# A change to a kernel

A Trainium2 kernel in raw Bass. Each change is traced through the code before it is run; then its result is given, and at the end why.

## The inputs

From the reference program:

~~~python
kernel_name = 'mk_xattn_seq_d2_seqx_r4_6e86c1'
~~~

The reference program's inputs, by name, type and shape:

~~~text
x: float32 [8, 256, 256]
ctx_1024: float32 [8, 256, 256]
mask_Bx1xSxS2_bk0: bool [8, 1, 256, 256]
mask_Bx1xSxS2_bf1: bool [8, 1, 256, 256]
mask_BxSxS2_ik1: int32 [8, 256, 256]
L0_xattn_sWq: float32 [256, 256]
L0_xattn_sbq: float32 [256]
L0_xattn_sWk: float32 [256, 256]
L0_xattn_sbk: float32 [256]
L0_xattn_sWv: float32 [256, 256]
L0_xattn_sbv: float32 [256]
L0_xattn_sWo: float32 [256, 256]
L0_xattn_sbo: float32 [256]
L0_xattn_cWq: float32 [256, 256]
L0_xattn_cbq: float32 [256]
L0_xattn_cWk: float32 [256, 256]
L0_xattn_cbk: float32 [256]
L0_xattn_cWv: float32 [256, 256]
L0_xattn_cbv: float32 [256]
L0_xattn_cWo: float32 [256, 256]
L0_xattn_cbo: float32 [256]
L0_xattn_W1: float32 [256, 1024]
L0_xattn_b1: float32 [1024]
L0_xattn_W2: float32 [1024, 256]
L0_xattn_b2: float32 [256]
L1_xattn_W_Q: float32 [256, 256]
L1_xattn_W_K: float32 [256, 256]
L1_xattn_W_V: float32 [256, 256]
L1_xattn_W_O: float32 [256, 256]
L1_xattn_gamma: float32 [256]
L1_xattn_beta: float32 [256]
~~~

## The kernel

This version passes the check below. Parts that the changes do not touch are left out, as marked.

~~~python
from contextlib import ExitStack
import numpy as np
import concourse.bass as bass
from concourse import mybir
P = 128
BATCH, TOKENS, WIDTH, HEADS, HIDDEN = 8, 256, 256, 16, 1024
HEAD = WIDTH // HEADS
STAGES = 3
UNITS = STAGES * BATCH
HALVES = WIDTH // P
PAIRS = HEADS // 2
PARTS = 3
HALF_ROWS = PARTS * HEAD
STACK_ROWS = 2 * HALF_ROWS
MAX_ROWS = STACK_ROWS + 4
BLOCKS = 2
BLOCK_PAIRS = PAIRS // BLOCKS
BLOCK_SLOTS = HEADS // BLOCKS
STACK_COPIES = 16 * 2 * PARTS
GROUPS = 4
LAG = 14
FIRST_T = HEADS - LAG
# ... lines 23 to 34 stand in the diff
BLOCKED = -2.0 ** 100
ALL_BLOCKED = TOKENS * BLOCKED
HUGE = 3.0e38
EPS = 1e-5
NEWTON = 3
NEWTON_OPS = 4 * NEWTON
F32 = mybir.dt.float32
F32R = mybir.dt.float32r
BF16 = mybir.dt.bfloat16
# ... lines 44 to 48 left out
class Unit:
    def __init__(self, n, n_min, p):
        self.n, self.p = n, p
        self.u = n * 2 + p
        self.u_min = 2 * n_min + p
        self.stage = self.u_min // BATCH
        self.valid = 0 <= self.u_min < UNITS
        self.batch = self.u - BATCH * self.stage
def reached(eng, sem, unit, per, count, back=0):
    least = per * (unit.u_min - back) + count
    if unit.u_min - back >= 0 and least > 0:
        eng.wait_ge(sem, unit.u * per + (count - per * back))
def landed(eng, sem, unit, per, back=0, count=None):
    if unit.u_min - 2 * back >= 0:
# ... lines 63 to 68 stand in the diff
STAGED = (2, 1, -2)
def steps():
    def work(i):
        out = []
        for par in range(2):
            for ahead in AHEAD:
                u = 2 * i + par + ahead
                has_stage = ahead in STAGED and 0 <= u < UNITS
                out.append((u // BATCH if has_stage else 0 <= u < UNITS, u >= 2))
        return out
    runs = []
    for i in range(-1, UNITS // 2 + 1):
# ... lines 81 to 85 left out
def run_steps(eng, body, before=None):
    for run, (first, end) in enumerate(steps()):
        if before and run in before:
# ... lines 89 to 108 left out
def build(nc, t):
    ctx = ExitStack()
    with ctx:
        def sb(name, shape, dt=F32):
            return ctx.enter_context(nc.sbuf_tensor(name, shape, dt))
        def sem(name):
            return ctx.enter_context(nc.semaphore(name))
        def sem2(name):
            return [sem(f"{name}{p}") for p in range(2)]
# ... lines 118 to 120 left out
        wo = [sb(f"wo{s}", [P, HALVES, WIDTH]) for s in range(STAGES)]
# ... lines 122 to 125 left out
        zero_col = sb("zero_col", [P, HALVES])
        b1 = sb("b1", [P, HIDDEN // P])
        b2 = sb("b2", [P, HALVES])
        gamma = sb("gamma", [P, WIDTH])
        beta = sb("beta", [P, WIDTH])
        ident = sb("ident", [P, P])
# ... lines 132 to 143 left out
        bias = two("bias", [P, HALVES, TOKENS], BF16)
# ... lines 145 to 159 left out
        sums = sb("sums", [P, GROUPS, TOKENS])
        rcp = sb("rcp", [P, HALVES, HEADS])
        res = two("res", [P, HALVES, TOKENS])
        hid = sb("hid", [P, HIDDEN // P, TOKENS])
        ctx_tok = hid[:, 0:HALVES]
        ctx_feat = hid[:, HALVES:2 * HALVES]
        stats = sb("stats", [P, HALVES, 6])
        aggr = sb("aggr", [P, HALVES, 2])
        var_eps = sb("var_eps", [P, HALVES])
        guess_bits = sb("guess_bits", [P, HALVES], I32)
        rstd = sb("rstd", [P, 2, HALVES])
        newton = sb("newton", [P, 3, HALVES])
        def bank(name):
            return ctx.enter_context(nc.psum_tensor(name, [P, 512], F32))
        ps_a = bank("ps_a")
        ps_s = [bank(f"ps_s{i}") for i in range(2)]
        ps_t = [bank(f"ps_t{i}") for i in range(2)]
        ps_o = bank("ps_o")
        ps_d = [bank(f"ps_d{i}") for i in range(2)]
        x_wait = nc.dram_tensor("x_wait", [UNITS, WIDTH, TOKENS], F32).ap()
        first_in = {c: sem(f"first_in_{c}") for c in "qkv"}
        cols_in, ident_in, signs_in, wo_in, sign_in, sign_set = (
            sem("cols_in"), sem("ident_in"), sem("signs_in"), sem("wo_in"), sem("sign_in"), sem("sign_set"))
        only_in, table_set = sem("only_in"), sem("table_set")
        late_in, last_in, ffn_in = sem("late_in"), sem("last_in"), sem("ffn_in")
        w_hi, w_lo_first, w_lo_late, x_hi, x_lo = sem("w_hi"), sem("w_lo_first"), sem("w_lo_late"), sem("x_hi"), sem("x_lo")
        const_set, ident_set, k_cols_set = sem("const_set"), sem("ident_set"), sem("k_cols_set")
        in_ready, mask_ready = sem2("in_ready"), sem2("mask_ready")
        stack_ready = [sem2(f"stack_ready_{j}_") for j in range(BLOCKS)]
        m_ready = [sem2(f"m_ready_{j}_") for j in range(BLOCKS)]
        res_ready, stored = sem2("res_ready"), sem2("stored")
        count_mm, q_mm, k_mm, v_mm = sem("count_mm"), sem("q_mm"), sem("k_mm"), sem("v_mm")
        m_turned, s_mm, t_mm, pv_mm = sem("m_turned"), sem("s_mm"), sem("t_mm"), sem("pv_mm")
        sums_turned, ctx_turned, o_mm = sem("sums_turned"), sem("ctx_turned"), sem("o_mm")
        hid_mm, ffn_mm = sem("hid_mm"), sem("ffn_mm")
        bias_set, bias_a_set, some_set, handed = sem("bias_set"), sem("bias_a_set"), sem("some_set"), sem("handed")
        q_out, k_out, v_out = sem("q_out"), sem("k_out"), sem("v_out")
        q_hi, k_hi, q_lo, k_lo, k_first_set = sem("q_hi"), sem("k_hi"), sem("q_lo"), sem("k_lo"), sem("k_first_set")
# ... lines 198 to 205 stand in the diff
        LATE = 3 + 2 + 2 + 2
        def col(stage, which):
            if stage == 2:
                return zero_col
            return cols[:, stage, "qkvo".index(which)]
        def landing(s, c):
            if s == 0:
                return probs[:, 0, "qkv".index(c)].rearrange("p (t e) -> p t e", t=HALVES)
            if s == 1:
                i = "qkv".index(c)
                return w1[:].rearrange("p t (n e) -> p (t n) e", e=WIDTH)[:, HALVES * i:HALVES * (i + 1)]
            return wo[0][:] if c == "k" else w_land[:]
# ... lines 218 to 221 left out
        def _(sp):
            def load(e):
                reached(sp, x_lo, e, 2, 2, back=1)
                apart(sp, sp_passed)
                x_in = t["x"][e.batch] if e.stage == 0 else x_wait[e.u]
# ... lines 227 to 229 left out
                if e.stage == 0:
                    for t_ in range(HALVES):
                        sp.dma_start(xq[:, t_], x_in[t_ * P:(t_ + 1) * P]).then_inc(in_ready[e.p], 16)
                else:
                    sp.dma_start(xq[:], feat(x_in)).then_inc(in_ready[e.p], 16)
                    sp.dma_start(xkv[:], feat(t["ctx"][e.batch])).then_inc(in_ready[e.p], 16)
# ... lines 236 to 243 left out
            def copy_stacks(a, j):
                reached(sp, t_mm, a, HEADS, BLOCK_SLOTS * (j + 1), back=2)
                apart(sp, sp_passed)
                for parts, stack, part, places, done in ((q_parts, q_stack, 0, (0, 1), q_hi), (q_parts, q_stack, 1, (2,), q_lo),
                                                         (k_parts, k_second, 0, (0, 2), k_hi), (k_parts, k_second, 1, (1,), k_lo)):
                    reached(sp, done, a, 1, 1)
                    apart(sp, sp_passed)
                    for c in places:
                        sp.dma_start(stack[j][a.p][2 * HEAD * c:2 * HEAD * (c + 1)].bitcast(F32),
                                     parts[:, part, j, :].bitcast(F32)).then_inc(stack_ready[j][a.p], 16)
            def copy_max(c, j):
                reached(sp, m_out, c, BLOCKS, j + 1)
                apart(sp, sp_passed)
                reached(sp, t_mm, c, HEADS, BLOCK_SLOTS * (j + 1), back=2)
                apart(sp, sp_passed)
                sp.dma_start(q_stack[j][c.p][STACK_ROWS:MAX_ROWS].bitcast(F32),
                             m_rows[:].bitcast(F32)).then_inc(m_ready[j][c.p], 16)
            def load_res(d):
                landed(sp, stored, d, 16, back=1)
                apart(sp, sp_passed)
# ... lines 264 to 272 stand in the diff
                    reached(sp, d_done, d, 1, 1)
                    apart(sp, sp_passed)
                    sp.dma_start(feat(x_wait[d.u + BATCH]), res[d.p][:]
                                 ).then_inc(stored[d.p], 16)
# ... lines 277 to 284 stand in the diff
                if a.valid:
                    copy_stacks(a, 0)
                if b.valid:
                    copy_max(b, 0)
                if a.valid:
                    copy_stacks(a, 1)
                if d.valid:
                    store(d)
            load(Unit(0, 0, 0))
            load_mask(Unit(0, 0, 0))
            sp.dma_start(cols[:], t["cols"]).then_inc(cols_in, 16)
# ... lines 296 to 301 stand in the diff
            def count_blocked(a, d):
                reached(pe, bias_a_set, a, 1, 1)
                reached(pe, k_out, a, HALVES, HALVES, back=1)
                if d.valid:
                    reached(pe, sums_out, d, BLOCKS, BLOCKS)
                for k in range(HALVES):
                    last = mm(ps_o[:, TOKENS:2 * TOKENS], ones[:], bias_a[:, k, :], start=(k == 0), stop=(k == HALVES - 1))
                last.then_inc(count_mm, 1)
            passes = [(k, left, right) for left, right in ((0, 0), (0, 1), (1, 0)) for k in range(HALVES)]
            def project(to, stationary, moving, done, m):
                for i, (k, left, right) in enumerate(passes):
                    last = mm(to[:, m * TOKENS:(m + 1) * TOKENS], stationary[:, left, k, m * P:(m + 1) * P],
                              moving[:, right, k, :], start=(i == 0), stop=(i == len(passes) - 1))
                if m == HALVES - 1:
                    last.then_inc(done, 1)
            def weights_ready(a, c):
                if a.u_min % BATCH == 0:
                    pe.wait_ge(w_lo_late if a.stage else w_lo_first, 3 * max(a.stage - 1, 0) + "qkv".index(c) + 1)
# ... lines 320 to 338 left out
            def scores(b, slot):
# ... lines 340 to 347 left out
                for q in range(HALVES):
                    last = mm(ps_s[slot % 2][:, q * TOKENS:(q + 1) * TOKENS],
# ... lines 350 to 352 left out
                last.then_inc(s_mm, 1)
            def turn_max(c, j, a):
                reached(pe, max_lo, c, BLOCKS, j + 1)
                to = ps_o if j else ps_a
# ... lines 357 to 367 left out
                for q in range(HALVES):
                    last = nc.tensor.transpose(to[0:4 * BLOCK_PAIRS, q * P:(q + 1) * P],
                                               mx_parts[:, q].bitcast(F32).rearrange("p h c r -> p (h c r)"), ident[:])
                last.then_inc(m_turned, 1)
            def scores_less_max(c, slot):
                j = block_of(slot)
                if slot == 0:
                    if c.u_min == 0:
# ... lines 376 to 378 left out
                if slot % BLOCK_SLOTS == 0:
                    landed(pe, m_ready[j], c, 16)
                reached(pe, exp_done, c, HEADS, slot - 1)
                if slot < 1:
                    reached(pe, exp_done, c, HEADS, HEADS + slot - 1, back=1)
                if not second(slot):
                    mm(ps_t[slot % 2][:], ident16[:], bias_c[c.p][:].rearrange("p t q -> p (t q)"), start=True, stop=False,
                       skip_group_check=True)
                k_stack = (k_second if second(slot) else k_first)[j][c.p]
                for k in range(HALVES):
                    last = mm(ps_t[slot % 2][:, k * TOKENS:(k + 1) * TOKENS],
                              k_stack[0:MAX_ROWS, pair_of(slot), k * P:(k + 1) * P],
# ... lines 391 to 412 stand in the diff
                    reached(pe, d_done, d, 1, 1, back=1)
                for g in range(GROUPS):
                    last = nc.tensor.transpose(ps_d[q][:, g * P:(g + 1) * P], sums[:, g, q * P:(q + 1) * P], ident[:])
                last.then_inc(sums_turned, 1)
            def turn_ctx(d):
                reached(pe, normed, d, 2, 2)
                for f in range(HALVES):
                    for q in range(HALVES):
                        last = nc.tensor.transpose(ps_d[0][:, f * TOKENS + q * P:f * TOKENS + (q + 1) * P],
                                                   ctx_tok[:, q, f * P:(f + 1) * P], ident[:])
                last.then_inc(ctx_turned, 1)
            def project_out(d, m):
                if m == 0:
                    reached(pe, ctx_out, d, HALVES, HALVES)
                w_out = wo[d.stage]
                if d.stage < 2:
                    for k in range(HALVES):
                        last = mm(ps_d[1][:, m * TOKENS:(m + 1) * TOKENS], w_out[:, k, m * P:(m + 1) * P],
                                  ctx_feat[:, k, :], start=(k == 0), stop=(k == HALVES - 1))
                else:
# ... lines 433 to 437 left out
                    for k in range(HALVES):
                        last = mm(ps_d[1][:, m * WIDTH + k * P:m * WIDTH + (k + 1) * P],
                                  res[d.p][:, k, m * P:(m + 1) * P], ident[:], start=False,
                                  stop=(k == HALVES - 1), skip_group_check=True)
                if m == HALVES - 1:
                    last.then_inc(o_mm, 1)
            def hidden(d, m2):
                if m2 == 0 and d.u_min == BATCH:
                    pe.wait_ge(ffn_in, 32)
                if m2 == 0:
                    pe.wait_ge(y_set, (d.batch + 1) * 2)
                elif m2 > 1:
                    pe.wait_ge(relu_done, d.batch * 8 + 2 * (m2 - 1))
                for m in range(2):
                    for k in range(HALVES):
                        o = (2 * m2 + m) * P
                        last = mm(ps_d[m2 % 2][:, m * TOKENS:(m + 1) * TOKENS], w1[:, k, o:o + P],
                                  res[d.p][:, k, :], start=(k == 0), stop=(k == HALVES - 1))
                last.then_inc(hid_mm, 1)
            def ffn_out(d, piece):
                m, part = divmod(piece, 2)
                if piece == 0:
                    pe.wait_ge(relu_done, (d.batch + 1) * 8)
                for k in range(4 * part, 4 * part + 4):
                    last = mm(ps_d[m][:, 0:TOKENS], w2[:, k, m * P:(m + 1) * P],
# ... lines 463 to 470 stand in the diff
                        count_blocked(a, d)
                    for j, of in ((0, b), (1, c)):
                        if of.valid and k == AT["pe_turn_max"][j]:
                            turn_max(of, j, a)
                    for q in range(HALVES):
                        if d.valid and k == AT["pe_turn_sums"][q]:
                            turn_sums(d, q)
                    for m in range(HALVES):
                        if a.valid and k == AT["pe_q"][m]:
                            project_q(a, m)
                    for m in range(HALVES):
                        if a.valid and k == AT["pe_k"][m]:
                            project_k(a, m)
                    for m in range(HALVES):
                        if a.valid and k == AT["pe_v"][m]:
                            project_v(a, m)
                    if b.valid:
                        scores(b, k)
                    if k < LAG and c.valid:
                        scores_less_max(c, k + FIRST_T)
                    if k >= LAG and b.valid:
                        scores_less_max(b, k - LAG)
# ... lines 493 to 498 stand in the diff
                    if d.valid and d.stage == 1:
                        for m2 in range(4):
                            if k == AT["pe_hidden"][m2]:
                                hidden(d, m2)
                        for piece in range(4):
                            if k == AT["pe_ffn_out"][piece]:
                                ffn_out(d, piece)
            def all_of_late():
# ... lines 507 to 510 left out
        def _(dve):
            nc.vector.memset(zero_col[:], 0.0).then_inc(const_set, 1)
# ... lines 513 to 515 left out
            for p in range(2):
                nc.vector.memset(v_c[p][:, :, :, HEAD:32], 1.0).then_inc(const_set, 1)
# ... lines 518 to 523 left out
            def take_q(a):
# ... lines 525 to 528 left out
                for m in range(HALVES):
                    nc.vector.scalar_tensor_tensor(out=qf[:, m], in0=ps_a[:, m * TOKENS:(m + 1) * TOKENS],
                                                   scalar=col(a.stage, "q")[:, m:m + 1], in1=some[:],
                                                   op0=ALU.add, op1=ALU.mult).then_inc(q_out, 1)
            def row_max(b, slot):
# ... lines 534 to 539 left out
                if second(slot):
                    nc.vector.tensor_reduce(mx[b.p][:, :, place[0], place[1], place[2]],
                                            ps_s[slot % 2][:].rearrange("p (t q) -> p t q", t=HALVES),
                                            AXIS.X, ALU.max).then_inc(max_set, 2)
                    return
                for q in range(HALVES):
                    at = ps_s[slot % 2][:, q * TOKENS:(q + 1) * TOKENS]
                    nc.vector.tensor_tensor_reduce(at, at, bias[b.p][:, q], 1.0, -HUGE, ALU.add, ALU.max,
                                                   mx[b.p][:, q, place[0], place[1], place[2]:place[2] + 1]
                                                   ).then_inc(max_set, 1)
            def set_max_lo(c, j):
                reached(dve, max_hi, c, BLOCKS, j + 1)
                nc.vector.tensor_tensor(mx_parts[:, :, :, 1], mx[c.p][:, :, j], mx_parts[:, :, :, 0].bitcast(F32),
                                        ALU.subtract).then_inc(max_lo, 1)
            def normalise(d, q):
# ... lines 555 to 561 left out
                to = ctx_tok[:, q].rearrange("p (s r) -> p s r", r=HEAD)
                nc.vector.tensor_tensor(to, of, rcp[:, q, :, None].broadcast_to([P, HEADS, HEAD]),
                                        ALU.mult).then_inc(normed, 1)
            def residual(d):
                reached(dve, o_mm, d, 1, 1)
                landed(dve, res_ready, d, 16)
                for m in range(HALVES):
                    out = nc.vector.scalar_tensor_tensor(out=res[d.p][:, m], in0=ps_d[1][:, m * TOKENS:(m + 1) * TOKENS],
                                                         scalar=col(d.stage, "o")[:, m:m + 1], in1=res[d.p][:, m],
                                                         op0=ALU.add, op1=ALU.add)
                    if d.stage == 1:
                        out.then_inc(y_set, 1)
                    else:
                        out.then_inc(d_done if m == HALVES - 1 else d_half_done, 1)
            def ffn_residual(d, m):
                dve.wait_ge(ffn_mm, d.batch * 2 + (m + 1))
                if m == 0:
                    dve.wait_ge(y_set, (d.batch + 1) * 2)
                out = nc.vector.scalar_tensor_tensor(out=res[d.p][:, m], in0=ps_d[m][:, 0:TOKENS],
                                                     scalar=b2[:, m:m + 1], in1=res[d.p][:, m],
# ... lines 582 to 590 stand in the diff
                    nc.vector.bn_aggr(aggr[:, m], stats[:, m]).then_inc(ln_aggr, 1)
                dve.wait_ge(ln_aggr, (d.batch + 1) * 2)
                nc.vector.tensor_scalar(var_eps[:], aggr[:, :, 1], EPS, None, ALU.add).then_inc(guess, 1)
                dve.wait_ge(guess, d.batch * 3 + 1)
                nc.vector.tensor_scalar(guess_bits[:], var_eps[:].bitcast(I32), 1, None,
                                        ALU.logical_shift_right).then_inc(guess, 1)
# ... lines 597 to 622 stand in the diff
                    nc.vector.tensor_tensor(w[0][c][:, 1], landing(0, c), w[0][c][:, 0].bitcast(F32), ALU.subtract
                                            ).then_inc(w_lo_first, 1)
                dve.wait_ge(cols_in, 16)
                dve.wait_ge(const_set, CONSTS)
                nc.vector.tensor_scalar(cols[:, :, 1], cols[:, :, 1], sign[:, 0:1], None, ALU.mult
                                        ).then_inc(k_cols_set, 1)
# ... lines 629 to 634 stand in the diff
                            set_max_lo(of, j)
                    if a.valid and k == AT["dve_some"]:
                        set_some(a)
                    for q in range(HALVES):
                        if d.valid and k == AT["dve_normalise"][q]:
                            normalise(d, q)
                    if a.valid and k == AT["dve_take_q"]:
                        take_q(a)
                    if b.valid:
                        row_max(b, k)
                    if d.valid and d.stage < 2 and k == AT["dve_residual"][d.stage]:
# ... lines 646 to 654 stand in the diff
            first_parts()
            run_steps(dve, step, {4: lambda: dve.wait_ge(late_in, 16 * LATE)})
        @block.scalar
        def _(act):
            def take_k(a):
                if a.u_min == 0:
                    act.wait_ge(k_cols_set, 1)
                reached(act, k_lo, a, 1, 1, back=1)
                apart(act, act_passed)
                reached(act, k_mm, a, 1, 1)
                for m in range(HALVES):
                    nc.scalar.activation(kf[:, m], ps_o[:, m * TOKENS:(m + 1) * TOKENS], ACT.Identity,
                                         bias=col(a.stage, "k")[:, m:m + 1], scale=sign[:, 0:1]).then_inc(k_out, 1)
            def part_k(a):
                reached(act, k_out, a, HALVES, HALVES)
                copied_before(a)
                nc.scalar.copy(k_parts[:, 0], kf[:]).then_inc(k_hi, 1)
# ... lines 672 to 675 left out
            def split_x(e):
                landed(act, in_ready, e, 32)
                reached(act, v_mm, e, 1, 1, back=1)
                if e.stage == 0:
                    nc.scalar.copy(xq_parts[:, 0], xq[:]).then_inc(x_hi, 2)
                else:
                    for x, parts in ((xq, xq_parts), (xkv, xkv_parts)):
                        nc.scalar.copy(parts[:, 0], x[:]).then_inc(x_hi, 1)
            def part_q(a):
                reached(act, q_out, a, HALVES, HALVES)
                copied_before(a)
                nc.scalar.copy(q_parts[:, 0], qf[:]).then_inc(q_hi, 1)
# ... lines 688 to 693 left out
            def set_max_hi(c, j):
                reached(act, max_set, c, 2 * HEADS, 2 * BLOCK_SLOTS * (j + 1))
                reached(act, m_turned, c, BLOCKS, j)
                nc.scalar.copy(mx_parts[:, :, :, 0], mx[c.p][:, :, j]).then_inc(max_hi, 1)
            def take_max(c, j):
# ... lines 699 to 703 left out
                nc.scalar.copy(m_rows[:], (ps_o if j else ps_a)[0:4 * BLOCK_PAIRS, 0:TOKENS]).then_inc(m_out, 1)
            def take_v(b):
                reached(act, v_mm, b, 1, 1)
                reached(act, pv_mm, b, BLOCKS, BLOCKS, back=2)
                nc.scalar.copy(v_c[b.p][:, :, :, 0:HEAD], ps_a[:].rearrange("p (m s r) -> p m s r", m=HALVES, r=HEAD)
                               ).then_inc(v_out, 1)
            def exp(c, slot):
                reached(act, t_mm, c, HEADS, slot + 1)
                if slot % BLOCK_SLOTS == 0:
                    reached(act, pv_mm, c, BLOCKS, block_of(slot) + 1, back=1)
                nc.scalar.activation(probs[:, block_of(slot), slot % BLOCK_SLOTS], ps_t[slot % 2][:], ACT.Exp,
                                     scale=SCALE).then_inc(exp_done, 1)
            def take_sums(c, half):
                reached(act, pv_mm, c, BLOCKS, half + 1)
                if half == 0:
                    reached(act, sums_turned, c, HALVES, HALVES, back=1)
                nc.scalar.copy(sums[:, 2 * half:2 * half + 2],
                               ps_o[:].rearrange("p (g q) -> p g q", g=2)).then_inc(sums_out, 1)
            def take_ctx(d):
                reached(act, ctx_turned, d, 1, 1)
                reached(act, o_mm, d, 1, 1, back=1)
                for f in range(HALVES):
                    nc.scalar.activation(ctx_feat[:, f], ps_d[0][:, f * TOKENS:(f + 1) * TOKENS], ACT.Identity,
                                         bias=col(d.stage, "v")[:, f:f + 1]).then_inc(ctx_out, 1)
            def relu(d, m2):
                act.wait_ge(hid_mm, d.batch * 4 + (m2 + 1))
# ... lines 730 to 736 stand in the diff
                    for j, of in ((0, b), (1, c)):
                        if of.valid and k == AT["act_max_hi"][j]:
                            set_max_hi(of, j)
                    for j, of in ((0, b), (1, c)):
                        if of.valid and k == AT["act_take_max"][j]:
                            take_max(of, j)
                    if d.valid and k == AT["act_take_ctx"]:
                        take_ctx(d)
                    if k < LAG and c.valid:
# ... lines 746 to 748 left out
                    if b.valid and k == AT["act_take_v"]:
                        take_v(b)
                    for j, of in ((0, a), (1, b)):
                        if of.valid and k == AT["act_k_first"][j]:
                            set_k_first(of, j)
                    if a.valid and k == AT["act_part_q"]:
# ... lines 755 to 769 left out
            act.dma_start(ident[:], t["ident"]).then_inc(ident_in, 16)
            act.dma_start(wo[0][:], feat(t["wo0"])).then_inc(wo_in, 16)
            act.wait_ge(const_set, CONSTS)
            nc.scalar.activation(mx[0][:, 0, 0, 0], zero_col[:, 0:1].broadcast_to([P, BLOCK_PAIRS]), ACT.Exp).then_inc(table_set, 1)
            act.wait_ge(table_set, 1)
            for c in "qkv":
                act.wait_ge(first_in[c], 16)
                nc.scalar.copy(w[0][c][:, 0], landing(0, c)).then_inc(w_hi, 1)
            def split_stage(s, which, landed_, count):
                def split():
                    act.wait_ge(landed_, 16 * count)
                    for c in which:
                        nc.scalar.copy(w[s % 2][c][:, 0], landing(s, c)).then_inc(w_hi, 1)
                return split
            def load_ffn():
                act.wait_ge(w_lo_late, 3)
                for to, name in ((w1, "w1"), (w2, "w2")):
                    act.dma_start(to[:], feat(t[name])).then_inc(ffn_in, 16)
# ... lines 788 to 790 left out
        def _(pool):
            def lo_x(e):
                for i, (x, parts) in enumerate(((xq, xq_parts), (xkv, xkv_parts))[0:1 if e.stage == 0 else 2]):
                    reached(pool, x_hi, e, 2, 2 if e.stage == 0 else i + 1)
                    nc.gpsimd.tensor_tensor(parts[:, 1], x[:], parts[:, 0].bitcast(F32), ALU.subtract
                                            ).then_inc(x_lo, 2 if e.stage == 0 else 1)
# ... lines 797 to 806 left out
            def set_bias_a(e):
# ... lines 808 to 812 left out
                nc.gpsimd.tensor_scalar(bias_a[:], raw[:, 0], is_, BLOCKED, ALU.is_equal, ALU.mult).then_inc(bias_a_set, 1)
            def set_bias(a):
# ... lines 815 to 818 left out
                nc.gpsimd.tensor_scalar(bias[a.p][:], raw[:, 1], is_, BLOCKED, ALU.is_equal, ALU.mult).then_inc(bias_set, 1)
# ... lines 820 to 824 left out
            def rstd_of(d):
                pool.wait_ge(guess, (d.batch + 1) * 3)
                for i in range(NEWTON):
                    now, new = rstd[:, i % 2], rstd[:, (i + 1) % 2]
                    done = d.batch * NEWTON_OPS + 4 * i
                    nc.gpsimd.tensor_tensor(newton[:, 0], now, now, ALU.mult).then_inc(rstd_set, 1)
                    pool.wait_ge(rstd_set, done + 1)
                    nc.gpsimd.tensor_tensor(newton[:, 1], newton[:, 0], var_eps[:], ALU.mult).then_inc(rstd_set, 1)
                    pool.wait_ge(rstd_set, done + 2)
                    apart(pool, pool_passed)
                    nc.gpsimd.tensor_scalar(newton[:, 2], newton[:, 1], -0.5, 1.5, ALU.mult, ALU.add
                                            ).then_inc(rstd_set, 1)
                    pool.wait_ge(rstd_set, done + 3)
                    nc.gpsimd.tensor_tensor(new, newton[:, 2], now, ALU.mult).then_inc(rstd_set, 1)
                    pool.wait_ge(rstd_set, done + 4)
            def step(e, a, b, c, d):
                for k in range(HEADS):
                    if a.valid and k == AT["pool_bias"]:
                        set_bias(a)
                    if a.valid and k == AT["pool_lo_q"]:
# ... lines 845 to 851 stand in the diff
                    if e.valid and k == AT["pool_x_lo"]:
                        if e.u_min == 0:
                            lo_x(e)
                            set_bias_a(e)
                        else:
                            set_bias_a(e)
                            lo_x(e)
            nc.gpsimd.dma_start(only_first[:], t["only_first"]).then_inc(only_in, 16)
            nc.gpsimd.dma_start(res[0][0:2 * 4 * BLOCK_PAIRS, 0], t["max_sign"]).then_inc(sign_in, 16)
            def set_signs():
                pool.wait_ge(sign_in, 16)
                nc.gpsimd.tensor_copy(max_sign[:], res[0][0:2 * 4 * BLOCK_PAIRS, 0]).then_inc(sign_set, 1)
                pool.wait_ge(sign_set, 1)
                apart(pool, pool_passed)
                for p in range(2):
                    for j in range(BLOCKS):
                        for version, k_stack in enumerate((k_first, k_second)):
                            rows = slice(version * 4 * BLOCK_PAIRS, (version + 1) * 4 * BLOCK_PAIRS)
                            nc.gpsimd.dma_start(k_stack[j][p][STACK_ROWS:MAX_ROWS].bitcast(F32), max_sign[rows].bitcast(F32)
                                                ).then_inc(signs_in, 16)
            def split_stage(s, which):
                for c in which:
                    part = w[s % 2][c]
# ... lines 875 to 884 left out
            def last_kv():
                split_stage(2, "q")
                pool.wait_ge(w_lo_late, 4)
                pool.wait_ge(o_mm, BATCH)
                apart(pool, pool_passed)
                load_last("kv")
            def load_late():
                for c in "qkv":
                    nc.gpsimd.dma_start(landing(1, c), feat(t[f"w{c}1"])).then_inc(late_in, 16)
                for s in range(1, STAGES):
                    nc.gpsimd.dma_start(wo[s][:], feat(t[f"wo{s}"])).then_inc(late_in, 16)
                for to, name in ((b1, "b1"), (b2, "b2")):
                    nc.gpsimd.dma_start(to[:], t[name]).then_inc(late_in, 16)
                for to, name in ((gamma, "gamma"), (beta, "beta")):
                    nc.gpsimd.dma_start(to[:], t[name].broadcast_to([P, WIDTH])).then_inc(late_in, 16)
# ... lines 900 to 943 left out
~~~

## The check

Each version is built for the chip and then run in the instruction-level simulator with its race detector on. The run must end, and the outputs must be finite and agree with the reference within bounds. A version can fail by a data race, a semaphore race, a deadlock, NaN or inf, wrong values, a read of memory that it has not written, or a refusal by the build. The simulator fills memory that was never written with NaN and refuses most reads of bytes that still belong to an earlier tile.

## Change 1, to the kernel above

~~~diff
--- before.py
+++ after.py
@@ -23,12 +23,13 @@
 AT = {
     "pe_turn_sums": (3, 3), "dve_normalise": (3, 3), "pe_turn_ctx": 5, "act_take_ctx": 5,
     "pe_project_out": ((7, 7), (6, 6), (6, 6)), "dve_residual": (8, 7), "dve_norm": 7, "pool_rstd": 9,
-    "dve_norm_out": (11, 14, 15), "pe_hidden": (9, 10, 10, 11), "act_relu": (9, 10, 10, 11),
+    "dve_norm_out": 13, "pe_hidden": (9, 10, 10, 11), "act_relu": (9, 10, 10, 11),
     "pe_ffn_out": (12, 13, 14, 14), "dve_ffn_residual": (14, 15),
     "act_max_hi": (8, 0), "dve_max_lo": (9, 1), "pe_turn_max": (10, 3), "act_take_max": (10, 3),
     "pe_weigh": (8, 0), "act_take_sums": (9, 1),
     "pool_bias": 1, "pool_hand_over": 14, "pool_bias_t": 14, "pe_count": 3, "dve_some": 3,
     "pe_q": (4, 4), "dve_take_q": 4, "act_part_q": 5, "pool_lo_q": 6, "pe_k": (5, 5), "act_take_k": 6, "act_part_k": (7, 6, 6), "pool_lo_k": 8,
+    "pe_last_sums": 10, "dve_last_normalise": 10, "pe_last_ctx": 12, "pe_last_weigh": 12, "pe_last_residual": 13,
     "act_k_first": (13, 4), "pe_v": (12, 13), "act_take_v": 1, "act_x_hi": 14, "pool_x_lo": 14,
 }
 SCALE = HEAD ** -0.5
@@ -63,6 +64,8 @@
         eng.wait_ge(sem[unit.p], (unit.n - back) * per + (per if count is None else count))
 def previous(unit):
     return Unit(unit.n - (1 - unit.p), (unit.u_min - 1) // 2, 1 - unit.p)
+def is_last(unit):
+    return unit.u_min == UNITS - 1
 def apart(eng, sem):
     eng.sem_inc(sem, 1)
 AHEAD = (2, 1, 0, -1, -2)
@@ -198,8 +201,11 @@
         max_set, max_hi, max_lo, m_out = sem("max_set"), sem("max_hi"), sem("max_lo"), sem("m_out")
         exp_done, sums_out, ctx_out, relu_done = sem("exp_done"), sem("sums_out"), sem("ctx_out"), sem("relu_done")
         rcp_set, normed, y_set, d_half_done = sem("rcp_set"), sem("normed"), sem("y_set"), sem("d_half_done")
-        d_done, ln_stats, ln_aggr, ln_gamma, ln_out = (
-            sem("d_done"), sem("ln_stats"), sem("ln_aggr"), sem("ln_gamma"), sem("ln_out"))
+        d_done, ln_stats, ln_aggr, ln_out = (
+            sem("d_done"), sem("ln_stats"), sem("ln_aggr"), sem("ln_out"))
+        last_pv, last_sums, last_turned, last_normed = sem("last_pv"), sem("last_sums"), sem("last_turned"), sem("last_normed")
+        last_rcp, last_ctx_turned, last_ctx_out = sem("last_rcp"), sem("last_ctx_turned"), sem("last_ctx_out")
+        last_o_mm, last_newton, last_stored = sem("last_o_mm"), sem("last_newton"), sem("last_stored")
         dve_passed, act_passed, sp_passed = sem("dve_passed"), sem("act_passed"), sem("sp_passed")
         guess, rstd_set, pool_passed = sem("guess"), sem("rstd_set"), sem("pool_passed")
         CONSTS, SIGNS = 6, 4 * BLOCKS
@@ -264,9 +270,15 @@
                 x_in = t["x"][d.batch] if d.stage == 0 else x_wait[d.u]
                 sp.dma_start(res[d.p][:], feat(x_in)).then_inc(res_ready[d.p], 16)
             def store(d):
-                if d.stage == 2:
+                if is_last(d):
+                    for m in range(HALVES):
+                        sp.wait_ge(ln_out, HALVES * d.batch + m + 1)
+                        apart(sp, sp_passed)
+                        sp.dma_start(t["out"][d.batch][m * P:(m + 1) * P], res[d.p][:, m]
+                                     ).then_inc(stored[d.p] if m else last_stored, 16)
+                elif d.stage == 2:
                     eng_out = t["out"][d.batch].rearrange("(t p) e -> p t e", p=P)
-                    sp.wait_ge(ln_out, d.batch + 1)
+                    sp.wait_ge(ln_out, HALVES * (d.batch + 1))
                     apart(sp, sp_passed)
                     sp.dma_start(eng_out, res[d.p][:]).then_inc(stored[d.p], 16)
                 else:
@@ -277,8 +289,10 @@
             def step(e, a, b, c, d):
                 if c.valid:
                     copy_max(c, 1)
-                if d.valid:
+                if d.valid and not is_last(d):
                     load_res(d)
+                if c.valid and is_last(c):
+                    load_res(c)
                 if e.valid and e.u_min > 0:
                     load(e)
                     load_mask(e)
@@ -296,6 +310,7 @@
             run_steps(sp, step)
             for p in range(2):
                 sp.wait_ge(stored[p], 16 * UNITS // 2)
+            sp.wait_ge(last_stored, 16)
         @block.tensor
         def _(pe):
             mm = nc.tensor.matmul
@@ -391,22 +406,23 @@
                               q_stack[j][c.p][0:MAX_ROWS, pair_of(slot), :], start=False, stop=(k == HALVES - 1),
                               skip_group_check=True)
                 last.then_inc(t_mm, 1)
-            def weigh_values(c, j, ahead):
-                reached(pe, exp_done, c, HEADS, BLOCK_SLOTS * (j + 1))
+            def weigh_values(c, j, ahead, groups=(0, 1)):
+                reached(pe, exp_done, c, HEADS, BLOCK_SLOTS * j + 4 * (groups[-1] + 1))
                 if j == 0:
                     reached(pe, v_out, c, 1, 1)
                     reached(pe, m_out, c, BLOCKS, BLOCKS)
                     if ahead.valid:
                         reached(pe, k_out, ahead, HALVES, HALVES)
                 reached(pe, sums_out, c, BLOCKS, j)
-                for g in range(2):
+                to = ps_t[0] if groups == (1,) else ps_o
+                for g in groups:
                     for k in range(HALVES):
                         for i in range(4):
-                            last = mm(ps_o[32 * i:32 * i + 32, g * TOKENS:(g + 1) * TOKENS],
+                            last = mm(to[32 * i:32 * i + 32, g * TOKENS:(g + 1) * TOKENS],
                                       v_c[c.p][:, k, BLOCK_SLOTS * j + 4 * g + i, :],
                                       probs[:, j, 4 * g + i, k * TOKENS:(k + 1) * TOKENS],
                                       start=(k == 0), stop=(k == HALVES - 1), tile_position=(0, 32 * i))
-                last.then_inc(pv_mm, 1)
+                last.then_inc(pv_mm if groups[-1] == 1 else last_pv, 1)
             def turn_sums(d, q):
                 if q == 0:
                     reached(pe, sums_out, d, 2, 2)
@@ -463,8 +479,57 @@
                               hid[:, k, :], start=(k == 0), stop=(k == HIDDEN // P - 1))
                 if part == 1:
                     last.then_inc(ffn_mm, 1)
+            def turn_last_sums(c, groups):
+                reached(pe, max_set, c, 2 * HEADS, 2 * HEADS)
+                if groups[0] == 0:
+                    reached(pe, sums_out, c, BLOCKS, 1)
+                else:
+                    pe.wait_ge(last_sums, groups[0] - 1)
+                    pe.wait_ge(last_normed, HALVES)
+                for q in range(HALVES):
+                    for g in groups:
+                        last = nc.tensor.transpose(ps_s[q][:, g * P:(g + 1) * P], sums[:, g, q * P:(q + 1) * P], ident[:])
+                last.then_inc(last_turned, 1)
+            def turn_last_ctx(c, f):
+                pe.wait_ge(last_normed, HALVES * (f + 1))
+                reached(pe, m_out, c, BLOCKS, BLOCKS)
+                reached(pe, v_out, c, 1, 1)
+                for q in range(HALVES):
+                    last = nc.tensor.transpose(ps_a[:, f * TOKENS + q * P:f * TOKENS + (q + 1) * P],
+                                               ctx_tok[:, q, f * P:(f + 1) * P], ident[:])
+                last.then_inc(last_ctx_turned, 1)
+            def last_residual(c):
+                landed(pe, res_ready, c, 16)
+                reached(pe, ctx_out, c, HALVES, HALVES, back=1)
+                reached(pe, d_done, c, 1, 1, back=1)
+                for m in range(HALVES):
+                    for k in range(HALVES):
+                        mm(ps_d[m][:, k * P:(k + 1) * P],
+                           res[c.p][:, k, m * P:(m + 1) * P], ident[:], start=(k == 0), stop=False,
+                           skip_group_check=True)
+            def last_out(d, k):
+                pe.wait_ge(last_ctx_out, k + 1)
+                for m in range(HALVES):
+                    last = mm(ps_d[m][:, 0:WIDTH], ctx_feat[:, k, m * P:(m + 1) * P],
+                              wo[d.stage][:, k, :], start=False, stop=(k == HALVES - 1), skip_group_check=True)
+                    if k == HALVES - 1:
+                        last.then_inc(last_o_mm, 1)
+            def finish(d):
+                weigh_values(d, 1, d, (1,))
+                for g in (2, 3):
+                    turn_last_sums(d, (g,))
+                last_out(d, 0)
+                turn_last_ctx(d, 1)
+                last_out(d, 1)
             def step(e, a, b, c, d):
+                if d.valid and is_last(d):
+                    finish(d)
+                    return
                 for k in range(HEADS):
+                    if c.valid and is_last(c) and k == AT["pe_last_sums"]:
+                        turn_last_sums(c, (0, 1))
+                    if c.valid and is_last(c) and k == AT["pe_last_ctx"]:
+                        turn_last_ctx(c, 0)
                     if d.valid and k == AT["pe_turn_ctx"]:
                         turn_ctx(d)
                     if a.valid and k == AT["pe_count"]:
@@ -493,6 +558,10 @@
                     for j, of in ((0, c), (1, d)):
                         if of.valid and k == AT["pe_weigh"][j]:
                             weigh_values(of, j, a)
+                    if c.valid and is_last(c) and k == AT["pe_last_weigh"]:
+                        weigh_values(c, 1, a, (0,))
+                    if c.valid and is_last(c) and k == AT["pe_last_residual"]:
+                        last_residual(c)
                     for m in range(HALVES):
                         if d.valid and k == AT["pe_project_out"][d.stage][m]:
                             project_out(d, m)
@@ -582,9 +651,14 @@
                                                      op0=ALU.add, op1=ALU.add)
                 out.then_inc(d_done if m == HALVES - 1 else d_half_done, 1)
             def norm(d):
-                reached(dve, o_mm, d, 1, 1)
+                def out_sum(m):
+                    return ps_d[m][:, 0:WIDTH] if is_last(d) else ps_d[1][:, m * WIDTH:(m + 1) * WIDTH]
                 for m in range(HALVES):
-                    nc.vector.bn_stats(stats[:, m], ps_d[1][:, m * WIDTH:(m + 1) * WIDTH]).then_inc(ln_stats, 1)
+                    if is_last(d):
+                        dve.wait_ge(last_o_mm, m + 1)
+                    else:
+                        reached(dve, o_mm, d, 1, 1)
+                    nc.vector.bn_stats(stats[:, m], out_sum(m)).then_inc(ln_stats, 1)
                 for m in range(HALVES):
                     dve.wait_ge(ln_stats, d.batch * 2 + (m + 1))
                     apart(dve, dve_passed)
@@ -597,26 +671,45 @@
                 dve.wait_ge(guess, d.batch * 3 + 2)
                 nc.vector.tensor_scalar(rstd[:, 0].bitcast(I32), guess_bits[:], -1.0, float(0x5F3759DF),
                                         ALU.mult, ALU.add).then_inc(guess, 1)
-            def norm_out(d, part):
-                dve.wait_ge(rstd_set, (d.batch + 1) * NEWTON_OPS)
-                if part == 0:
-                    landed(dve, res_ready, d, 16)
-                    for m in range(HALVES):
-                        out = nc.vector.tensor_scalar(res[d.p][:, m], ps_d[1][:, m * WIDTH:(m + 1) * WIDTH],
-                                                      aggr[:, m, 0:1], rstd[:, NEWTON % 2, m:m + 1],
-                                                      ALU.subtract, ALU.mult)
-                        out.then_inc(d_done if m == HALVES - 1 else d_half_done, 1)
-                elif part == 1:
-                    reached(dve, d_done, d, 1, 1)
-                    reached(dve, d_half_done, d, 1, 1)
-                    nc.vector.tensor_tensor(res[d.p][:], res[d.p][:],
-                                            gamma[:, None, :].broadcast_to([P, HALVES, WIDTH]),
-                                            ALU.mult).then_inc(ln_gamma, 1)
-                else:
-                    dve.wait_ge(ln_gamma, d.batch + 1)
-                    nc.vector.tensor_tensor(res[d.p][:], res[d.p][:],
-                                            beta[:, None, :].broadcast_to([P, HALVES, WIDTH]),
-                                            ALU.add).then_inc(ln_out, 1)
+                landed(dve, res_ready, d, 16)
+                for m in range(HALVES):
+                    nc.vector.scalar_tensor_tensor(out=res[d.p][:, m], in0=out_sum(m),
+                                                   scalar=aggr[:, m, 0:1], in1=gamma[:], op0=ALU.subtract, op1=ALU.mult
+                                                   ).then_inc(d_done if m == HALVES - 1 else d_half_done, 1)
+            def last_rstd(d):
+                dve.wait_ge(guess, (d.batch + 1) * 3)
+                for i in range(NEWTON):
+                    now, new = rstd[:, i % 2], rstd[:, (i + 1) % 2]
+                    nc.vector.scalar_tensor_tensor(out=newton[:, 0], in0=now, scalar=-0.5, in1=now, op0=ALU.mult, op1=ALU.mult
+                                                   ).then_inc(last_newton, 1)
+                    dve.wait_ge(last_newton, 3 * i + 1)
+                    nc.vector.tensor_tensor(newton[:, 1], newton[:, 0], var_eps[:], ALU.mult).then_inc(last_newton, 1)
+                    dve.wait_ge(last_newton, 3 * i + 2)
+                    nc.vector.scalar_tensor_tensor(out=new, in0=newton[:, 1], scalar=1.5, in1=now, op0=ALU.add, op1=ALU.mult
+                                                   ).then_inc(last_newton, 1)
+                    dve.wait_ge(last_newton, 3 * i + 3)
+            def norm_out(d):
+                if not is_last(d):
+                    dve.wait_ge(rstd_set, (d.batch + 1) * NEWTON_OPS)
+                reached(dve, d_done, d, 1, 1)
+                reached(dve, d_half_done, d, 1, 1)
+                for m in range(HALVES):
+                    nc.vector.scalar_tensor_tensor(out=res[d.p][:, m], in0=res[d.p][:, m], scalar=rstd[:, NEWTON % 2, m:m + 1],
+                                                   in1=beta[:], op0=ALU.mult, op1=ALU.add).then_inc(ln_out, 1)
+            def normalise_last(c, f):
+                dve.wait_ge(last_turned, 1 if f == 0 else 3)
+                heads = slice(BLOCK_SLOTS * f, BLOCK_SLOTS * (f + 1))
+                if f == 0:
+                    reached(dve, ctx_turned, c, 1, 1, back=1)
+                for q in range(HALVES):
+                    by_head = ps_s[q][:].rearrange("p (s c) -> p s c", c=32)
+                    nc.vector.reciprocal(rcp[:, q, heads], by_head[:, heads, HEAD]).then_inc(last_rcp, 1)
+                for q in range(HALVES):
+                    by_head = ps_s[q][:].rearrange("p (s c) -> p s c", c=32)
+                    dve.wait_ge(last_rcp, HALVES * f + q + 1)
+                    nc.vector.tensor_tensor(ctx_tok[:, q].rearrange("p (s r) -> p s r", r=HEAD)[:, heads],
+                                            by_head[:, heads, 0:HEAD], rcp[:, q, heads, None].broadcast_to([P, BLOCK_SLOTS, HEAD]),
+                                            ALU.mult).then_inc(last_normed, 1)
             def first_parts():
                 for i, c in enumerate("qkv"):
                     dve.wait_ge(w_hi, i + 1)
@@ -629,6 +722,12 @@
                 dve.wait_ge(ident_in, 16)
                 nc.vector.tensor_copy(ident16[:], ident[:]).then_inc(ident_set, 1)
             def step(e, a, b, c, d):
+                if d.valid and is_last(d):
+                    normalise_last(d, 1)
+                    norm(d)
+                    last_rstd(d)
+                    norm_out(d)
+                    return
                 for k in range(HEADS):
                     for j, of in ((0, b), (1, c)):
                         if of.valid and k == AT["dve_max_lo"][j]:
@@ -646,9 +745,10 @@
                         residual(d)
                     if d.valid and d.stage == 2 and k == AT["dve_norm"]:
                         norm(d)
-                    for part in range(3):
-                        if d.valid and d.stage == 2 and k == AT["dve_norm_out"][part]:
-                            norm_out(d, part)
+                    if c.valid and is_last(c) and k == AT["dve_last_normalise"]:
+                        normalise_last(c, 0)
+                    if d.valid and d.stage == 2 and k == AT["dve_norm_out"]:
+                        norm_out(d)
                     for m in range(HALVES):
                         if d.valid and d.stage == 1 and k == AT["dve_ffn_residual"][m]:
                             ffn_residual(d, m)
@@ -730,7 +830,22 @@
                 for m in range(2):
                     nc.scalar.activation(hid[:, 2 * m2 + m], ps_d[m2 % 2][:, m * TOKENS:(m + 1) * TOKENS], ACT.Relu,
                                          bias=b1[:, 2 * m2 + m:2 * m2 + m + 1]).then_inc(relu_done, 1)
+            def take_last_sums(g):
+                nc.scalar.copy(sums[:, g], (ps_o if g == 2 else ps_t[0])[:, (g - 2) * TOKENS:(g - 1) * TOKENS]).then_inc(last_sums, 1)
+            def take_last_ctx(f):
+                act.wait_ge(last_ctx_turned, f + 1)
+                nc.scalar.activation(ctx_feat[:, f], ps_a[:, f * TOKENS:(f + 1) * TOKENS], ACT.Identity,
+                                     bias=zero_col[:, f:f + 1]).then_inc(last_ctx_out, 1)
             def step(e, a, b, c, d):
+                if d.valid and is_last(d):
+                    act.wait_ge(last_pv, 1)
+                    take_last_sums(2)
+                    reached(act, o_mm, d, 1, 1, back=1)
+                    take_last_ctx(0)
+                    reached(act, pv_mm, d, BLOCKS, BLOCKS)
+                    take_last_sums(3)
+                    take_last_ctx(1)
+                    return
                 for k in range(HEADS):
                     if d.valid and k == AT["act_take_sums"][1]:
                         take_sums(d, 1)
@@ -845,7 +960,7 @@
                         lo_q(a)
                     if a.valid and k == AT["pool_lo_k"]:
                         lo_k(a)
-                    if d.valid and d.stage == 2 and k == AT["pool_rstd"]:
+                    if d.valid and d.stage == 2 and not is_last(d) and k == AT["pool_rstd"]:
                         rstd_of(d)
                     if a.valid and k == AT["pool_hand_over"]:
                         hand_over(a)
~~~

### Trace

1. The diff in order.
   - `AT`: `dve_norm_out` becomes one slot, 13; five `pe_last_*`/`dve_last_*` slots appear.
   - `is_last`: u_min == 23.
   - Semaphores: `ln_gamma` goes, ten `last_*` are added.
   - SP `store`: two half stores for unit 23, and `ln_out` now counts 2 per unit. SP `step`: `load_res` for unit 23 moves one step earlier. The end adds a wait on `last_stored`.
   - PE `weigh_values`: a `groups` argument, `ps_t[0]` for group (1,), `last_pv`.
   - PE: `turn_last_sums` (`ps_s`), `turn_last_ctx` (`ps_a`), `last_residual` and `last_out` (`ps_d[0]`, `ps_d[1]`), `finish`.
   - DVE: `norm` applies mean and gamma; `norm_out` applies rstd and beta; `last_rstd`, `normalise_last` and a final branch are added.
   - ACT: `take_last_sums`, `take_last_ctx`, a final branch.
   - Pool: `rstd_of` is skipped for unit 23.

2. Which steps see unit 23? `2 * i + par + ahead`: at i=12, par 0 gives c=23, d=22; par 1 gives d=23, with a, b, c, e at 24 or above, all invalid. At i=11 a, b and c are valid, so the work signature differs, and i=12 is a run of its own. `u_min` is exact there. An early return at par 1 therefore drops only d work.

3. SP counts. `load_res(c)` for n=11, p=1 waits for `stored[1]` ≥ 10*16+16 = 176, which is eleven stores, units 1 to 21. Store 21 was issued in the preceding step, so this is met. It also covers unit 15's write of `x_wait[23]`, the source. `d.valid and not is_last(d)` prevents a second load; `res_ready[1]` ends at 192. `stored[1]` ends at 176+16 = 192, as the tail demands; m=0 gives `last_stored` 16. The half stores wait for `ln_out` 15 and 16; `norm_out` gives 2 per batch, 14 before unit 23. Each is one output row block from `res[:, m]`. Closed.

4. `norm` for ordinary stage-2 units. It waits for `o_mm`, so the PE reads of `res[d.p]` inside `project_out` are done before `res` is overwritten; `landed(dve, res_ready, ...)` orders the DMA. The pointer scalar `aggr[:, m, 0:1]` follows the `ln_aggr` wait. in0 is PSUM, and gamma and the output are SBUF, so there is one PSUM tensor input. (x-mean)*gamma, then *rstd + beta, equals the old result. `norm_out` waits for `d_done` and `d_half_done`, so the same-engine read-after-write of `res` is covered, a hazard the Trainium skill warns about on the VectorE page. `d_done` now fires sooner; does anything still read `ps_d[1]` afterwards? `norm_out` reads only `res`, `rstd` and `beta`. Closed.

5. Block 0 of unit 23. PE k=8 weighs block 0 with `exp_done` 8, and ACT k=9 copies `ps_o` to `sums[:, 0:2]`. PE k=10 waits for `sums_out` and all 32 of `max_set`, so both `ps_s` banks are free, and puts g=0,1 into columns 0:256. `last_turned` is 1. DVE k=10 waits for that and for unit 22's `ctx_turned`, which frees `ctx_tok`. Heads 0:8 of 32 columns are 0:256, matching. `last_rcp` reaches 2 before the products, and `last_normed` reaches 2.

6. PE k=12: `turn_last_ctx(c, 0)` waits for `last_normed` 2, `m_out` and `v_out`, the last readers of `ps_a`. It takes `ctx_tok` columns 0:128, heads 0 to 7 by 16. Then `weigh_values(c, 1, a, (0,))` waits for `exp_done` count 8+4 = 12. PE has issued slot 14 by then, so exps 0 to 11 can finish: no cycle. It writes `ps_o` 0:256 after `sums_out` 1.

7. PE k=13: `last_residual`. Could it hit a live bank? `ctx_out` of 22 frees `ps_d[0]` and `d_done` of 22 frees `ps_d[1]`, since both bn_stats and the m=0 operation precede m=1 on the strict FIFO VectorE. For each m, k=0 starts and clears the bank's bits. k=1 without start finds clear bits in columns 128:256 and overwrites. Both halves are then set and `last_out` adds onto them. This agrees with the `has_written` rule on the Trainium skill's PSUM page. `lhsT = res[:, k, m*P:...]` with identity gives tokens by features k. Right shapes.

8. `finish` on PE against ACT and DVE.
   - PE weighs group 1 after `exp_done` 16, into `ps_t[0]` 256:512. Exp 14 read that bank and is done. Each quadrant gets its own start at k=0, and accumulates at k=1. `pv_mm` reaches 48.
   - ACT: `last_pv` 1, copy g=2 from `ps_o` 0:256; `o_mm` of 22 frees `ctx_feat`; `last_ctx_turned` 1, copy of f=0, `last_ctx_out` 1; `pv_mm`, copy g=3 from `ps_t[0]` 256:512; then f=1.
   - `sums[:, 2:4]` from unit 22 was turned before, since `take_sums(c, 0)` waited for `sums_turned`.
   - PE g=2 waits for `last_sums` 1, g=3 for 2, and both for `last_normed` 2, so DVE has left `ps_s`. `last_turned` becomes 3.
   - DVE waits for 3, reads columns 256:512, brings `last_rcp` to 4 and `last_normed` to 4.
   - PE `last_out(d, 0)` waits for `last_ctx_out` 1, which the ACT order provides. `turn_last_ctx(d, 1)` needs `last_normed` 4, then ACT f=1, then `last_out(d, 1)`.
   The chain has no cycle.

9. Could `turn_last_ctx(d, 1)` write bank `ps_a` while ACT reads its first half? `last_out(d, 0)` precedes it on PE and holds `pe.wait_ge(last_ctx_out, k + 1)` at 1, so the read has ended. The `ps_o` copy of g=2 has no later PE writer in that bank.

10. Last norm. bn_stats m=0 waits for `last_o_mm` 1 and reads `ps_d[0]` while PE may write `ps_d[1]`: separate banks. `res` is written only after both waits. `guess` reaches 24. `last_rstd` computes ((-0.5 y*y)*v + 1.5)*y three times; the waits 3i+1 to 3i+3 match three increments per trip and end at 9. The result is in `rstd[:, 1]`, the index `NEWTON % 2`. Pool's reads of `var_eps` and `newton` for unit 22 ended before `norm_out(22)` passed `rstd_set`. The read of `rstd[:, 1]` by `norm_out(22)` precedes on the FIFO queue the guess operations that DVE itself awaits.

11. `wo[2][:, k, :]` with `ctx_feat[:, k, m*P:...]` gives tokens by 256 features in `ps_d[m][:, 0:WIDTH]`, what `out_sum` reads. The "v" bias in stage 2 is `zero_col`, as used. Nothing printed waits for unit 23's `o_mm`, `normed` or `rstd_set`. The named semaphores come to under 100 of the 256 on the core, of which some are reserved. The helper lines left out of `run_steps` are assumed to call the printed `step` bodies with the units that `steps()` counts.

12. No fault was met. The riskiest access is the second-half transpose into `ps_a` beside ACT's read of the first half, closed by the `last_ctx_out` wait in `last_out(d, 0)`. The next is `last_residual` in both `ps_d` banks, closed by `ctx_out` and `d_done` of unit 22. The forecast is that the version passes.

Verdict before the run: it passes the check (chance of passing: 88 in 100).

### Result

The version passed the check.

## Why change 1 passed

A near version failed with a data race:

~~~text
PsumBankConflict: PSUM bank conflict (core 0): DVE READ(ps_d0) and the earlier PE WRITE(ps_d0) both use PSUM bank 6, partitions 0-31, and nothing orders them: the earlier instruction is PE instruction #4176 and engine DVE is only synchronized with PE instructions through #4175.
Prior Instruction I-6818 :  PE Matmult out=[dt.float32@ps_d0_set+256:[[512, 128], [1, 256]]] in=[dt.float32@wo2_set+256:[[512, 128], [1, 256]], dt.float32@hid_set+896:[[2048, 128], [1, 128]]] start_tensor_calc=False stop_tensor_calc=True tile_size=(128, 128) tile_position=(0, 0)  update:S[last_o_mm]++1
[cut]
~~~

From that version to this one:

~~~diff
--- before.py
+++ after.py
@@ -502,13 +502,14 @@
                 landed(pe, res_ready, c, 16)
                 reached(pe, ctx_out, c, HALVES, HALVES, back=1)
+                reached(pe, d_done, c, 1, 1, back=1)
                 for m in range(HALVES):
                     for k in range(HALVES):
-                        mm(ps_d[0][:, m * WIDTH + k * P:m * WIDTH + (k + 1) * P],
-                           res[c.p][:, k, m * P:(m + 1) * P], ident[:], start=(m == 0 and k == 0), stop=False,
+                        mm(ps_d[m][:, k * P:(k + 1) * P],
+                           res[c.p][:, k, m * P:(m + 1) * P], ident[:], start=(k == 0), stop=False,
                            skip_group_check=True)
             def last_out(d, k):
                 pe.wait_ge(last_ctx_out, k + 1)
                 for m in range(HALVES):
-                    last = mm(ps_d[0][:, m * WIDTH:(m + 1) * WIDTH], ctx_feat[:, k, m * P:(m + 1) * P],
+                    last = mm(ps_d[m][:, 0:WIDTH], ctx_feat[:, k, m * P:(m + 1) * P],
                               wo[d.stage][:, k, :], start=False, stop=(k == HALVES - 1), skip_group_check=True)
                     if k == HALVES - 1:
@@ -651,5 +652,6 @@
                 out.then_inc(d_done if m == HALVES - 1 else d_half_done, 1)
             def norm(d):
-                out_sum = ps_d[0 if is_last(d) else 1]
+                def out_sum(m):
+                    return ps_d[m][:, 0:WIDTH] if is_last(d) else ps_d[1][:, m * WIDTH:(m + 1) * WIDTH]
                 for m in range(HALVES):
                     if is_last(d):
@@ -657,5 +659,5 @@
                     else:
                         reached(dve, o_mm, d, 1, 1)
-                    nc.vector.bn_stats(stats[:, m], out_sum[:, m * WIDTH:(m + 1) * WIDTH]).then_inc(ln_stats, 1)
+                    nc.vector.bn_stats(stats[:, m], out_sum(m)).then_inc(ln_stats, 1)
                 for m in range(HALVES):
                     dve.wait_ge(ln_stats, d.batch * 2 + (m + 1))
@@ -672,5 +674,5 @@
                 landed(dve, res_ready, d, 16)
                 for m in range(HALVES):
-                    nc.vector.scalar_tensor_tensor(out=res[d.p][:, m], in0=out_sum[:, m * WIDTH:(m + 1) * WIDTH],
+                    nc.vector.scalar_tensor_tensor(out=res[d.p][:, m], in0=out_sum(m),
                                                    scalar=aggr[:, m, 0:1], in1=gamma[:], op0=ALU.subtract, op1=ALU.mult
                                                    ).then_inc(d_done if m == HALVES - 1 else d_half_done, 1)
~~~

The easiest break is the tail of unit 23, where normalisation of token half m=0 starts while PE may still be finishing half m=1. In `norm`, DVE passes `dve.wait_ge(last_o_mm, m + 1)` at value 1 and runs `bn_stats`. The increment to 1 comes from the m=0 matmul of `last_out(d, 1)`, and the m=1 matmul follows it with no wait by DVE.

This version is safe because `last_out` writes `ps_d[m][:, 0:WIDTH]` and `out_sum(m)` reads `ps_d[m][:, 0:WIDTH]`, so the two engines hold different banks. The near version put both halves in `ps_d[0]`. Its message names the write at `ps_d0_set+256`, with inputs `wo2_set+256` and `hid_set+896`. That is k=1, m=1, PE #4176, while DVE was synchronised only through #4175. The DVE read is likely the m=0 `bn_stats`, since the message does not print that instruction. Disjoint columns did not help.

The deciding rule is in the message and on the Trainium skill's PSUM page: accesses by two engines must be ordered by bank and quadrant, not by address.

Using `ps_d[1]` brings in an earlier reader, unit 22's norm, which must end before the first write. The added `reached(pe, d_done, c, 1, 1, back=1)` in `last_residual` states that order. The `last_normed` wait of `turn_last_ctx(c, 0)` at k=12 already implies it, since `normalise_last(c, 0)` follows `norm(22)` on DVE. Dropping that wait alone was not run.

On a chip. No chip run of this version is shown, and a pass in the simulator leaves that open.

The trace in hindsight. The forecast was right. Step 10 decided it ("separate banks"), together with step 7, which orders the first PE write to `ps_d[1]` after unit 22's `d_done`.

Step 2 is false in "At i=11 a, b and c are valid". That holds for par 0 (23, 22, 21), but at par 1 a is unit 24 and invalid. The work lists of i=11 and i=12 still differ, so its conclusion stands.

Step 12 ranked `ps_a` as riskiest; the near run shows that the `ps_d` halves were the place that broke.

Step 11 judged the unprinted lines of `run_steps` by assumption. The pass settles that doubt, and the absence of a cycle in step 8, for the simulator only.

To carry over. When a PSUM result is consumed in pieces on a per-piece semaphore count, check that the piece still being written is in another bank or quadrant than the piece being read, or that its writer waits for that read, and that a newly used bank's previous reader is awaited before its first write.
